# A change to a kernel

A Trainium2 kernel in raw Bass. Each change is traced through the code before it is run; then its result is given, and at the end why.

## The kernel

This version passes the check below. Parts that the changes do not touch are left out, as marked.

~~~python
import concourse.bass as bass
from concourse import mybir
from contextlib import ExitStack
F32 = mybir.dt.float32
I32 = mybir.dt.int32
BF16 = mybir.dt.bfloat16
F16 = mybir.dt.float16
ALU = mybir.AluOpType
ACT = mybir.ActivationFunctionType
AXX = mybir.AxisListType.X
ds = bass.ds
SP = mybir.EngineType.SP
DVE = mybir.EngineType.DVE
POOL = mybir.EngineType.Pool
def build(nc, x, src, dst, W1, b1, W2, b2, ln1_g, ln1_b, ln2_g, ln2_b, ei_w1, ei_b1, ei_w2, ei_b2,
          eu_w1, eu_b1, eu_w2, eu_b2, lne_g, lne_b, ew_w, ew_b, L1_W, L1_b, out):
    P = 128
    N, D = x.shape
    E = src.shape[0]
    NT = -(-N // P)
    NPAD = NT * P
    FULL = N // NT
    REST = N - FULL * NT
    SUB = 4
    GE = SUB * P
    U = 4
# ... lines 27 to 30 left out
    WIN = 32
    MAXR = N // WIN + 1
    NALL = NPAD + WIN
# ... lines 34 to 37 left out
    CW = 11
# ... lines 39 to 43 left out
    CELLS = NT * CW
    CN = CG * CW
    QG = G * GE // CGE
    assert SUB * SW == P and STEPS % 2 == 1 and SUB * HT <= 512
# ... lines 48 to 53 stand in the diff
    LN_EPS = 1e-5
    def done(i):
        return i + 1 + CREDIT
    ctx = ExitStack()
    with ctx:
        sb = lambda n, s, d=F32: ctx.enter_context(nc.sbuf_tensor(n, s, d))
        sem = lambda n: ctx.enter_context(nc.semaphore(n))
        dram = lambda n, s, d=F32: nc.dram_tensor(n, s, d, kind="Internal").ap()
        rel_d = dram("rel_d", (EPAD,))
        span_d = dram("span_d", (G,), I32)
        base_d = dram("base_d", (G,), I32)
        deg_d = dram("deg_d", (2, NPAD))
        srcp_d = dram("srcp_d", (EPAD,), BF16)
        kept_d = dram("kept_d", (G, P, SUB * D))
        cbase_d = dram("cbase_d", (QG,), I32)
        cspan_d = dram("cspan_d", (QG,), I32)
# ... lines 70 to 78 stand in the diff
        area = counts_sb[:, NT * D:2 * NT * D]
        counts = counts_sb[:, :].bitcast(BF16).rearrange("p (b t n) -> p b t n", b=2, t=NT)
        big = area[:, :].rearrange("p (t d) -> p t d", d=D)
        rows_first = counts_sb[:, 0:2 * U * SUB * (ED + D)].rearrange("p (s u j f) -> p s u j f", s=2, u=U, j=SUB)
        rows_again = counts_sb[:, 0:2 * U * SUB * (PR + D)].rearrange("p (s u j f) -> p s u j f", s=2, u=U, j=SUB)
        assert 2 * U * SUB * (ED + D) <= NT * D and 2 * U * SUB * (PR + D) <= 2 * NT * D and WE <= P
# ... lines 85 to 101 left out
        pieces = sb("pieces", [P, 3 * NT * D // 2 + 2 * 2 * (P + CELLS + 1) // 2])
# ... lines 103 to 108 left out
        o6 = GE
# ... lines 110 to 115 left out
        parts = pieces[:, o6:o6 + 2 * U * D].rearrange("p (s f) -> p s f", s=2)
        o6 += 2 * U * D
        folded = pieces[:, o6:o6 + 2 * U * SW].rearrange("p (s w) -> p s w", s=2)
        o6 += 2 * U * SW
        junk = pieces[:, o6:o6 + U * SUB * HT].rearrange("p (j t) -> p j t", j=U * SUB)
        o6 += U * SUB * HT
# ... lines 122 to 128 stand in the diff
        s_off = sb("s_off", [P, 1])
        wd = sb("wd", [P, U * SUB])
        wr = sb("wr", [P, U * SUB])
        acc = sb("acc", [P, NALL])
        rel = sb("rel", [P, K])
        ew = sb("ew", [P, K])
        rawz = sb("rawz", [P, K])
        tmpb = sb("tmpb", [P, K])
        idx = sb("idx", [P, 2, U * SUB], I32)
        o_idx = 3 * NT * D // 2 - K
        idx_all = pieces[:, o_idx:o_idx + K].bitcast(I32)
# ... lines 140 to 146 stand in the diff
        zw16 = sb("zw16", [P, U * SUB])
        zl16 = sb("zl16", [P, U * SUB])
# ... lines 149 to 151 left out
        tT = pieces[:, o5:o5 + U * GE].rearrange("p (u e) -> p u e", u=U)
        o5 += U * GE
        te = pieces[:, o9:o9 + 2 * SUB * ED].rearrange("p (s j f) -> p s j f", s=2, j=SUB)
# ... lines 155 to 161 stand in the diff
        staged_sums = sb("staged_sums", [P, 2, CN])
        iota_row0 = sb("iota_row0", [P, WIN])
        iota_row = sb("iota_row", [P, WIN])
        iota_i = sb("iota_i", [P, WIN], I32)
# ... lines 166 to 171 stand in the diff
        s1 = sb("s1", [P, NT])
        s2 = sb("s2", [P, NT])
# ... lines 174 to 203 left out
        pb = lambda n: ctx.enter_context(nc.psum_tensor(n, [P, 512], F32))
        pt = [pb("pt0"), pb("pt1")]
        pu = [pb("pu0"), pb("pu1")]
        pz = [pb("pz0"), pb("pz1")]
        pd = [pb("pd0"), pb("pd1")]
        s_load = sem("loaded")
        s_store = sem("stored")
# ... lines 211 to 216 left out
        s_win = [[sem(f"window_in{s}_{u}") for u in range(U)] for s in range(2)]
        s_hotT = sem("hotT_ready")
        s_hot = sem("hot_ready")
        s_t = sem("t_done")
# ... lines 221 to 248 left out
        s_consts = sem("constants_made")
# ... lines 250 to 261 left out
        s_tab = sem("table_tiles_ready")
# ... lines 263 to 273 left out
        s_split = sem("third_piece_made")
        s_code = sem("codes_made")
        s_upper = sem("upper_half_marked")
        s_stats2 = sem("x_statistics")
        s_var2 = sem("x_variance")
# ... lines 279 to 291 stand in the diff
            nc.gpsimd.sem_clear(range(all_sems[0].num, all_sems[0].num + len(all_sems)))
            nc.all_engine_barrier()
        def chain(eng, sm):
            n = [0]
            def link(ins):
                n[0] += 1
                ins.then_inc(sm, 1)
                eng.wait_ge(sm, n[0])
# ... lines 300 to 305 left out
        TB = GE // P
        CHUNKS = [(c * TB, min(TB, NT - c * TB)) for c in range(-(-NT // TB))]
        NC = len(CHUNKS)
        PIECES = [(0, 3 * TB), (3 * TB, 6 * TB), (6 * TB, 9 * TB), (9 * TB, NT)]
        piece_of = lambda t: min(t // (3 * TB), 3)
        LAST_OF = [3, 6, 9, NC]
# ... lines 312 to 317 left out
        ROUND = 1.5 * 2.0 ** 23
# ... lines 319 to 343 left out
        zeros = stage[0:WIN, :, :].rearrange("p s d -> p (s d)")
# ... lines 345 to 358 left out
        with nc.Block() as block:
            @block.gpsimd
            def _(pool):
# ... lines 362 to 371 left out
                nc.gpsimd.iota(iota_i[:, :], pattern=[[1, WIN]], base=0, channel_multiplier=0).then_inc(s_pool, 1)
                nc.gpsimd.iota(iota_c[:, :], pattern=[[0, 1]], base=-ED, channel_multiplier=1).then_inc(s_pool, 1)
                nc.gpsimd.iota(cells_i, pattern=[[1, CELLS + 1]], base=1, channel_multiplier=0).then_inc(s_pool, 1)
                nc.gpsimd.iota(parts_i, pattern=[[1, P]], base=0, channel_multiplier=0).then_inc(s_pool, 1)
                nc.gpsimd.iota(sw_i, pattern=[[1, SW], [0, U * SUB]], base=0, channel_multiplier=0).then_inc(s_pool, 1)
# ... lines 377 to 382 stand in the diff
                def rows_in(rows_i, given, s_):
                    m = GP // 16 * 16
# ... lines 385 to 390 left out
                for k, (a, b) in enumerate(PIECES):
                    x_parts(sp, x, a, b, s_x[k], True)
# ... lines 393 to 400 stand in the diff
                sp.dma_start(rel_d.rearrange("(p e) -> p e", p=GP), gdst).then_inc(s_store, 16)
                sp.wait_ge(s_relq, 6 + QS)
                sp.dma_start(cbase_d.rearrange("(p q) -> p q", p=GP), cint[:, 0:QS]).then_inc(s_store, 16)
# ... lines 404 to 407 left out
                rows_of = lambda d_: d_.rearrange("(p t) f -> p t f", t=NT)
                for k, (a, b) in enumerate(PIECES):
                    sp.wait_ge(s_norm, LAST_OF[k])
# ... lines 411 to 422 stand in the diff
                    act.dma_start(d_, s_).then_inc(s_weights, 16)
                load(w_pq[:, 0:ED], ei_w1[0:D, :])
# ... lines 425 to 437 left out
                def root(k):
                    a, b = PIECES[k]
                    act.wait_ge(s_var, 4 * k + 4)
                    nc.scalar.activation(var[:, a:b], var[:, a:b], ACT.Sqrt, bias=eps_ln[:, 0:1]).then_inc(s_sqrt, 1)
                def normalize(c):
                    a, n = CHUNKS[c]
                    act.wait_ge(s_scaled, 2 * piece_of(a) + 2)
                    for t in range(a, a + n):
                        last = nc.scalar.activation(h_sb[:, t, :], x_sb[:, t, :], ACT.Relu,
                                                    bias=shift0[:, t:t + 1], scale=rstd[:, t:t + 1])
                    last.then_inc(s_norm, 1)
                def fetch(c):
# ... lines 450 to 453 left out
                    nc.scalar.activation(turned[:, c % 2, 0:n * P], pt[c % 2][:, 0:n * P], ACT.Copy).then_inc(s_turned, 1)
# ... lines 455 to 479 left out
            def _(pe):
# ... lines 481 to 488 left out
                def project(c):
                    a, n = CHUNKS[c]
                    pe.wait_ge(s_turned, c + 1)
                    if c >= 2:
                        pe.wait_ge(s_tab, c - 1)
# ... lines 494 to 517 left out
                nc.tensor.transpose(pd[0][0:ED, 256:256 + P], wv[:, 0:ED], ident[:, :]).then_inc(s_t, 1)
# ... lines 519 to 527 left out
                mm(pd[1][:, 140:142], ones[:, :], prod[:, :]).then_inc(s_t, 1)
            @block.vector
            def _(dve):
# ... lines 531 to 538 left out
                nc.vector.tensor_copy(sw_ids.rearrange("p w c -> p (w c)"), sw_i).then_inc(s_consts, 1)
                nc.vector.tensor_scalar(neg_p[0:HP, :], iota_c[0:HP, :], float(ED), -1.0, ALU.add, ALU.mult)
                nc.vector.tensor_scalar(neg_p[HP:P, :], iota_c[HP:P, :], float(ED - HP), -1.0, ALU.add, ALU.mult)
# ... lines 542 to 547 stand in the diff
                v = gdst.rearrange("p (u e) -> p u e", u=U)
                rel_link(nc.vector.tensor_reduce(gmin, v, axis=AXX, op=ALU.min))
                rel_link(nc.vector.tensor_reduce(gmax, v, axis=AXX, op=ALU.max))
                for u in range(U):
                    rel_link(nc.vector.tensor_scalar(v[:, u, :], v[:, u, :], gmin[:, u:u + 1], None, ALU.subtract))
                rel_link(nc.vector.tensor_tensor(gmax, gmax, gmin, ALU.subtract))
# ... lines 554 to 578 left out
                def biased(c):
                    a, n = CHUNKS[c]
                    dve.wait_ge(s_proj, c + 1)
                    nc.vector.tensor_tensor(big[:, a:a + n, :], pu[c % 2][:, 0:n * P].rearrange("p (t f) -> p t f", f=P),
                                            pq_bias[:, :].unsqueeze(1).broadcast_to([P, n, P]), ALU.add).then_inc(s_tab, 1)
# ... lines 584 to 588 left out
                dve.wait_ge(s_consts, 1)
# ... lines 590 to 630 left out
                nc.vector.tensor_tensor(lvec[:, 3:4], lvec[:, 0:1], lvec[:, 2:3], ALU.mult).then_inc(s_dve, 1)
# ... lines 632 to 637 left out
                dve.wait_ge(s_t, 1)
# ... lines 639 to 641 left out
                dve.wait_ge(s_t, 2)
# ... lines 643 to 666 left out
        def reset_windows(clear_weights=False, clear_rows=0):
            with nc.Block() as block:
# ... lines 669 to 671 left out
                    sp.wait_ge(s_load, 16)
                @block.vector
# ... lines 674 to 679 stand in the diff
                    if clear_rows:
                        nc.vector.memset(acc[0:clear_rows, 0:NPAD], 0.0)
            end_stage()
# ... lines 683 to 688 stand in the diff
            sp.dma_start(kept_d[ds(it * U + u, 1), :, :].rearrange("o p (j d) -> (o p) j d", d=D),
                         rows[:, par, u, :, keep:keep + D]).then_inc(s_keep[par][u], 16)
        def gather_rows(pool, rows, table, width, free):
            def step(it, par, k, first):
# ... lines 693 to 696 left out
                nc.gpsimd.tensor_copy(idx[:, par, :], idx_all[:, ds(it * U * SUB, U * SUB)]).then_inc(s_idx, 1)
# ... lines 698 to 716 left out
        def bases_of(eng, it):
            return nc.values_load_multi_w_load_instructions(
                base_sb[0:1, ds(it * U, U)], engines=(eng,), min_val=0, max_val=NALL - WIN)[1]
# ... lines 720 to 727 stand in the diff
                def _(sp):
                    def windows_of(it, par, k, u, firsts):
# ... lines 730 to 738 stand in the diff
                            windows_of(it, par, 0, u, firsts)
                    def step(it, par, k):
                        firsts = bases_of(SP, it + 1)
                        for u in range(U):
                            keep_rows(sp, rows, it - 1, 1 - par, k - 1 + par, u, width)
                            sp.wait_ge(used, done((it - 1) * U + u))
                            windows_of(it + 1, 1 - par, k + par, u, firsts)
                    first_windows(0, 0)
                    first_windows(1, 1)
# ... lines 748 to 754 stand in the diff
                    step(STEPS - 2, 1, STEPS // 2 - 1)
                    for u in range(U):
                        keep_rows(sp, rows, STEPS - 2, 1, STEPS // 2 - 1, u, width)
# ... lines 758 to 764 stand in the diff
                @block.gpsimd
                def _(pool):
                    gather_rows(pool, rows, gtab, width + D, used)
                @block.vector
# ... lines 769 to 778 stand in the diff
                        if update:
                            dve.wait_ge(s_z, done(i))
                            z = pz[u % 2][:, 0:SUB * (ED + 1)].rearrange("p (j f) -> p j f", f=ED + 1)
# ... lines 782 to 784 left out
                        else:
# ... lines 786 to 788 left out
                            nc.vector.tensor_tensor(te[:, u % 2, :, :], rows[:, par, u, :, 0:ED], q, ALU.add
                                                    ).then_inc(s_t, 1)
                            dve.wait_ge(s_t, done(i))
                            nc.vector.scalar_tensor_tensor(te[:, u % 2, :, :].rearrange("p j f -> p (j f)"),
                                                           te[:, u % 2, :, :].rearrange("p j f -> p (j f)"), 0.0,
                                                           wl4[:, :, :].rearrange("p j f -> p (j f)"),
                                                           ALU.max, ALU.mult).then_inc(s_relu, 1)
# ... lines 796 to 799 left out
                    def link(it, k, ins):
                        ins.then_inc(s_dve, 1)
                        dve.wait_ge(s_dve, it * LINKS + k)
# ... lines 803 to 819 left out
                    def hot_of(it):
                        dve.wait_ge(s_sum, done(it * U - 1))
                        nc.vector.tensor_tensor(
                            hot[:, :, :], iota_row[:, :].unsqueeze(2).broadcast_to([P, WIN, U * SUB]),
                            rel[:, ds(it * U * SUB, U * SUB)].unsqueeze(1).broadcast_to([P, WIN, U * SUB]),
                            ALU.is_equal).then_inc(s_hot, 1)
# ... lines 826 to 836 left out
                    def step(it, par, k, behind, last):
                        if behind > 1:
                            keep_weights(it - 2)
                            firsts = bases_of(DVE, it - 2)
                        for u in range(U):
# ... lines 842 to 851 left out
                            if behind > 0 and update and u == 1:
                                scale(it - 1)
                        if update:
                            variance(it)
                    for s_ in (s_zcp, s_hot, s_kept, s_acc) + ((s_hotT,) if update else (s_t, s_relu)):
                        dve.sem_inc(s_, CREDIT)
# ... lines 858 to 864 stand in the diff
                    step(1, 1, 0, 1, False)
                    with dve.Fori(0, (STEPS - 3) // 2) as q:
# ... lines 867 to 869 left out
                    if update:
                        scale(STEPS - 1)
                    for it in (STEPS - 2, STEPS - 1):
                        keep_weights(it)
                        firsts = bases_of(DVE, it)
# ... lines 875 to 879 left out
                def _(pe):
                    def t_of(it, par, k, u):
# ... lines 882 to 890 left out
                        for j in range(SUB):
                            nc.tensor.matmul(pu[u % 2][:, j * P:(j + 1) * P], rows[:, par, u, j, ED:PR],
                                             ident[:, :], start=(j == 0), stop=False, is_transpose=True,
# ... lines 894 to 905 stand in the diff
                        pe.wait_ge(s_urelu if update else s_relu, done(i))
                        pe.wait_ge(s_zcp, done(i - 2))
                        for j in range(SUB):
                            if update:
                                o = pz[u % 2][:, j * (ED + 1):(j + 1) * (ED + 1)]
                                nc.tensor.matmul(o, tT[0:WE, u, j * P:(j + 1) * P], wz[0:WE, :], start=True, stop=False)
# ... lines 912 to 927 left out
                    def q_of(it, par, k, u):
                        i = it * U + u
                        pe.wait_ge(s_hotT, done(i))
                        pe.wait_ge(s_zcp, done(i - 2))
# ... lines 932 to 939 stand in the diff
                            if not update:
                                q_of(it, par, k, u)
# ... lines 942 to 968 left out
                def _(act):
                    for s_ in (s_sig,) + ((s_relu, s_urelu) if update else (s_hotT, s_sq)):
# ... lines 971 to 984 stand in the diff
                        nc.scalar.activation(v16[:, :], v16[:, :], ACT.Sqrt, bias=eps_ln[:, 0:1]).then_inc(s_sqrt, 1)
                    def weights_of(it):
                        if update:
# ... lines 988 to 992 left out
                        nc.scalar.activation(wts[:, :, :, 0], zl16[:, :].rearrange("p (u j) -> p u j", u=U),
                                             ACT.Sigmoid, bias=(zb if update else ewl)[:, 0:1],
                                             scale=-1.0 if update else 1.0).then_inc(s_sig, 1)
                    def relus(it, u):
                        i = it * U + u
                        act.wait_ge(s_t, done(i))
# ... lines 999 to 1002 left out
                        nc.scalar.activation(uT[:, u % 2, :], pu[u % 2][:, :], ACT.Relu,
                                             bias=eub1[:, 0:1]).then_inc(s_urelu, 1)
# ... lines 1005 to 1041 left out
        def sum_kept_round(x_again=False):
# ... lines 1043 to 1058 left out
            with nc.Block() as block:
                @block.sync
                def _(sp):
                    def load(it, par):
                        for q in range(PAIRS):
                            sp.wait_ge(s_sq, done(it * PAIRS + q - 2 * PAIRS))
                            for h in range(2):
                                sp.dma_start(srcp_row[h * HP:(h + 1) * HP, par * PAIRS + q, :],
                                             srcp_d[ds((it * U + 2 * q + h) * GE, GE)].rearrange("(o e) -> o e", o=1)
                                             .broadcast_to([HP, GE])).then_inc(s_win[par][q], 16)
# ... lines 1069 to 1084 left out
                def _(act):
# ... lines 1086 to 1088 left out
                    def one_hots(it, par, k):
                        for q in range(PAIRS):
                            n = it * PAIRS + q
                            slot = par * PAIRS + q
                            act.wait_ge(s_win[par][q], 32 * (k + 1))
                            act.wait_ge(s_oh, done(n - 1))
                            nc.scalar.activation(dist, srcp_row[:, slot, :], ACT.Square,
                                                 bias=neg_p[:, 0:1]).then_inc(s_sq, 1)
                            act.wait_ge(s_sq, done(n))
                            act.wait_ge(s_look, looked_to(2 * (n - 2 * PAIRS) + 1))
                            nc.scalar.activation(hotp[:, slot, :], dist, ACT.Relu,
                                                 bias=1.0, scale=-1.0).then_inc(s_oh, 1)
# ... lines 1101 to 1167 left out
                def _(dve):
# ... lines 1169 to 1172 left out
                    def window_hits(it):
                        dve.wait_ge(s_hot, done(it - 1))
                        nc.vector.tensor_tensor(win_hit, sw_ids,
                                                rel_h[:, ds(it * NS, NS)].unsqueeze(1).broadcast_to([P, SW, NS]),
                                                ALU.is_equal).then_inc(s_hit, 1)
# ... lines 1178 to 1187 left out
                    def weigh(it):
                        dve.wait_ge(s_pick, done(it * U + U - 1))
                        nc.vector.tensor_tensor(wr[:, :], wd[:, :], ew[:, ds(it * NS, NS)], ALU.mult).then_inc(s_w, 1)
                    def hot_of(it, par):
# ... lines 1192 to 1194 left out
                        nc.vector.tensor_tensor(hotw[:, par, :, :], win_hit,
                                                wr[:, :].unsqueeze(1).broadcast_to([P, SW, NS]),
                                                ALU.mult).then_inc(s_hot, 1)
# ... lines 1198 to 1205 left out
                def _(pool):
# ... lines 1207 to 1209 left out
                    def step(it, par, k, before, left):
                        pool.wait_ge(s_staged, done(it))
                        firsts = bases_of(POOL, it)
# ... lines 1213 to 1226 left out
        def count_round():
# ... lines 1228 to 1230 left out
            with nc.Block() as block:
# ... lines 1232 to 1286 left out
                def _(act):
# ... lines 1288 to 1297 left out
                    def stage_sums(b, par):
                        act.wait_ge(s_prod, done(b))
                        act.wait_ge(s_acc, done((b - 2) * CG + CG - 1 + CG))
                        nc.scalar.activation(staged_sums[:, par, :], pz[par][:, 0:CN], ACT.Copy).then_inc(s_staged, 1)
# ... lines 1302 to 1315 left out
                def _(pool):
                    pool.sem_inc(s_acc, CREDIT + CG)
                    def batch(b, par):
                        pool.wait_ge(s_staged, done(b))
                        for g0 in range(0, CG, U):
                            n = min(U, CG - g0)
                            firsts = nc.values_load_multi_w_load_instructions(
# ... lines 1323 to 1356 left out
        def variance(dve, sm, h, lanes, mean_, gap_, var_):
# ... lines 1358 to 1360 left out
            nc.vector.tensor_tensor(gap_[:, a:b], me, mo, ALU.subtract).then_inc(sm, 1)
            dve.wait_ge(sm, 5 * h + 2)
            nc.vector.scalar_tensor_tensor(gap_[:, a:b], gap_[:, a:b], 0.25, gap_[:, a:b],
                                           ALU.mult, ALU.mult).then_inc(sm, 1)
            nc.vector.tensor_tensor(var_[:, a:b], ve, vo, ALU.add).then_inc(sm, 1)
            dve.wait_ge(sm, 5 * h + 4)
            nc.vector.scalar_tensor_tensor(var_[:, a:b], var_[:, a:b], 1.0 / D, gap_[:, a:b],
                                           ALU.mult, ALU.add).then_inc(sm, 1)
        def row_scales(dve, s_root, sm, h, mean_, var_, rstd_, shift_):
# ... lines 1370 to 1373 left out
            nc.vector.scalar_tensor_tensor(shift_[:, a:b], mean_[:, a:b], -0.5, rstd_[:, a:b],
                                           ALU.mult, ALU.mult).then_inc(sm, 1)
# ... lines 1376 to 1397 left out
        def copy_turned(act, c, turned_):
# ... lines 1399 to 1402 left out
            nc.scalar.activation(turned_[:, c % 2, 0:n * P], pu[c % 2][:, 0:n * P], ACT.Copy).then_inc(s_turned, 1)
# ... lines 1404 to 1420 left out
        def finish_first():
            both = counts_sb[:, 0:2 * NT * D].rearrange("p (t f) -> p t f", f=2 * D)
            staged_, turned_, _, lanes, (mean_, gap_, var_, rstd_, shift_, *_) = room(pieces)
            banks = [pz, pd]
            with nc.Block() as block:
# ... lines 1426 to 1430 left out
                def _(pe):
                    def project(c):
                        n = CHUNKS[c][1]
                        pe.wait_ge(s_turned, c + 1)
                        if c >= 2:
                            pe.wait_ge(s_tab, c - 1)
# ... lines 1437 to 1453 left out
                def _(dve):
                    def affine(c):
# ... lines 1456 to 1458 left out
                        nc.vector.tensor_tensor(v, v, bc_rows(2, n), ALU.mult).then_inc(s_aff, 1)
                        dve.wait_ge(s_aff, 2 * c + 1)
                        nc.vector.tensor_tensor(v, v, bc_rows(3, n), ALU.add).then_inc(s_aff, 1)
                    def take(c):
# ... lines 1463 to 1465 left out
                        nc.vector.tensor_copy(both[:, a:a + m, :], banks[c % 2][0][:, 0:m * 2 * D].rearrange(
                            "p (t f) -> p t f", f=2 * D)).then_inc(s_tab, 1)
# ... lines 1468 to 1491 left out
                def _(act):
                    def root(h):
                        a, b = HALVES[h]
                        act.wait_ge(s_var, 5 * h + 5)
                        nc.scalar.activation(var_[:, a:b], var_[:, a:b], ACT.Sqrt, bias=eps_ln[:, 0:1]).then_inc(s_sqrt, 1)
                    def normalize(c):
                        a, n = CHUNKS[c]
                        act.wait_ge(s_scaled, 2 if c < HALF else 4)
                        for t in range(a, a + n):
                            last = nc.scalar.activation(h_sb[:, t, :], h_sb[:, t, :], ACT.Identity,
                                                        bias=shift_[:, t:t + 1], scale=rstd_[:, t:t + 1])
# ... lines 1503 to 1528 left out
                def _(sp):
                    rows_of = lambda d_: d_.rearrange("(p t) f -> p t f", t=NT)
                    for k, (a, b) in enumerate(PIECES):
                        sp.wait_ge(s_aff, 2 * LAST_OF[k])
                        sp.dma_start(rows_of(tab_pr)[:, a:b, PR:PR + D], h_sb[:, a:b, :]).then_inc(s_store, 16)
# ... lines 1534 to 1540 stand in the diff
            staged_, turned_, rest_, lanes, (mean_, gap_, var_, rstd_, shift_, *_) = room(area)
            code = tmpb
            with nc.Block() as block:
                @block.gpsimd
                def _(pool):
# ... lines 1546 to 1548 left out
                    def rest_of(c):
                        a, n = CHUNKS[c]
                        pool.wait_ge(s_cast, c + 1)
                        if c >= 2:
                            pool.wait_ge(s_split, c - 1)
                        nc.gpsimd.tensor_tensor(tiles(rest_[:, c % 2, :], n), h_sb[:, a:a + n, :], h3[:, 0, a:a + n, :],
                                                ALU.subtract).then_inc(s_rest, 1)
                    def codes():
                        link = chain(pool, s_code)
                        pool.wait_ge(s_upper, 2)
# ... lines 1559 to 1573 left out
                def _(pe):
                    def project(c):
                        n = CHUNKS[c][1]
                        pe.wait_ge(s_turned, c + 1)
                        if c >= 2:
                            pe.wait_ge(s_tab, c - 1)
# ... lines 1580 to 1593 left out
                def _(dve):
                    def affine(c):
# ... lines 1596 to 1598 left out
                        nc.vector.tensor_tensor(v, v, bc_rows(4, n), ALU.mult).then_inc(s_aff, 1)
# ... lines 1600 to 1603 left out
                    def split(c):
                        a, n = CHUNKS[c]
                        dve.wait_ge(s_cast2, c + 1)
                        dve.wait_ge(s_upper, 2)
                        nc.vector.tensor_tensor(h3[:, 2, a:a + n, :], tiles(rest_[:, c % 2, :], n), h3[:, 1, a:a + n, :],
                                                ALU.subtract).then_inc(s_split, 1)
                    def own_part(c):
# ... lines 1611 to 1613 left out
                        nc.vector.tensor_tensor(h_sb[:, a:a + n, :], tiles(pz[c % 2], n), bc_rows(6, n),
                                                ALU.add).then_inc(s_tab, 1)
                    nc.vector.tensor_tensor(ew[:, :], idx_all, srct[:, :], ALU.subtract).then_inc(s_upper, 1)
                    nc.vector.tensor_scalar(code[:, :], srct[:, :], float(NT), None, ALU.is_ge).then_inc(s_upper, 1)
# ... lines 1618 to 1633 left out
                    dve.wait_ge(s_stats2, HALF)
# ... lines 1635 to 1643 left out
                    dve.wait_ge(s_stats2, NC)
# ... lines 1645 to 1653 left out
                def _(act):
                    def root(sm, done_, h):
                        a, b = HALVES[h]
                        act.wait_ge(sm, 5 * h + 5)
                        nc.scalar.activation(var_[:, a:b], var_[:, a:b], ACT.Sqrt, bias=eps_ln[:, 0:1]).then_inc(done_, 1)
                    def normalize(c):
                        a, n = CHUNKS[c]
                        act.wait_ge(s_scaled, 2 if c < HALF else 4)
                        for t in range(a, a + n):
                            last = nc.scalar.activation(h_sb[:, t, :], h_sb[:, t, :], ACT.Identity,
                                                        bias=shift_[:, t:t + 1], scale=rstd_[:, t:t + 1])
                        last.then_inc(s_norm, 1)
                    def rows_of_last(c):
                        a, n = CHUNKS[c]
                        act.wait_ge(s_scaled2, 2 if c < HALF else 4)
                        for t in range(a, a + n):
                            last = nc.scalar.activation(h_sb[:, t, :], x_sb[:, t, :], ACT.Relu,
                                                        bias=shift_[:, t:t + 1], scale=rstd_[:, t:t + 1])
                        last.then_inc(s_norm2, 1)
                        act.wait_ge(s_norm2, c + 1)
                        nc.scalar.activation(h3[:, 0, a:a + n, :], h_sb[:, a:a + n, :], ACT.Copy).then_inc(s_cast, 1)
                    def second_piece(c):
                        a, n = CHUNKS[c]
                        act.wait_ge(s_rest, c + 1)
                        act.wait_ge(s_upper, 1)
# ... lines 1679 to 1707 left out
                def _(sp):
                    sp.dma_start(rel[:, :], cell_d).then_inc(s_load, 16)
                    sp.dma_start(base_sb[:, :], cbase_d.rearrange("(o g) -> o g", o=1)).then_inc(s_load, 16)
                    for k, (a, b) in enumerate(PIECES):
                        sp.wait_ge(s_aff, 2 * LAST_OF[k])
                        sp.dma_start(x_d.rearrange("(p t) d -> p t d", t=NT)[:, a:b, :], x_sb[:, a:b, :]).then_inc(s_store, 16)
                    sp.wait_ge(s_store, 16 * len(PIECES))
                    sp.wait_ge(s_load, 32)
            end_stage()
        def finish_last():
            staged_ = room(pieces)[0]
            norms, scales_ = s1, s2
            with nc.Block() as block:
# ... lines 1721 to 1729 left out
                def _(dve):
# ... lines 1731 to 1748 left out
                    def add_x(c):
# ... lines 1750 to 1752 left out
                        nc.vector.tensor_tensor(x_sb[:, a:a + n, :], x_sb[:, a:a + n, :], big[:, a:a + n, :],
                                                ALU.add).then_inc(s_tab, 1)
# ... lines 1755 to 1767 left out
                def _(act):
                    act.preload_act_table(ACT.Sqrt)
                    def square(c):
                        a, n = CHUNKS[c]
                        act.wait_ge(s_aggs, c + 1)
                        nc.scalar.activation(h_sb[:, a:a + n, :], big[:, a:a + n, :], ACT.Square).then_inc(s_sq, 1)
# ... lines 1774 to 1800 left out
        def transpose_project(source, weight=None, width=D, into=None, add=False, to_acc=False):
            TB = GE // P
# ... lines 1803 to 1961 left out
~~~

## The check

Each version is built for the chip and then run in the instruction-level simulator with its race detector on. The run must end, and the outputs must be finite and agree with the reference within bounds. A version can fail by a data race, a semaphore race, a deadlock, NaN or inf, wrong values, a read of memory that it has not written, or a refusal by the build. The simulator fills memory that was never written with NaN and refuses most reads of bytes that still belong to an earlier tile. The race detector takes semaphore waits and drains, with what follows from them, as order. Queue order serves between TensorE's matmuls and transposes, except in the row-tile case below; on another engine it does not order a compute instruction's write after an earlier compute instruction's read, whatever the distance. It also counts as data races, when nothing orders them, two engines on one PSUM bank and 32-partition quadrant, reads included; two matmuls from different row tiles of one tiling mode into one bank and quadrant; and two Pool instructions in which different Q7 cores both read or both write the same 16 partitions, the cores being counted from each operand's start partition. A wait on an engine's compute instruction covers its earlier compute instructions. Most reads of SBUF or PSUM bytes last written under another tensor's name are refused, padding included.

## Change 1, to the kernel above

~~~diff
--- before.py
+++ after.py
@@ -48,6 +48,7 @@
     assert CB * CG <= QG and CB % 2 == 1 and CG % 2 == 0 and CGE <= 256
     ED = ei_w2.shape[0]
     WE = ED + WIN
+    TRI = 3 * WIN
     PR = ED + D
     K = G * SUB
     CREDIT = 4
@@ -70,9 +71,9 @@
         cell_d = dram("cell_d", (P, K))
         x_d = dram("x_d", (NPAD, D))
         tab_p = dram("tab_p", (NPAD, ED + D))
-        tab_q = dram("tab_q", (NALL, ED))
+        tab_q = dram("tab_q", (NALL, 3, ED), BF16)
         tab_pr = dram("tab_pr", (NPAD, PR + D))
-        tab_qs = dram("tab_qs", (NALL, PR))
+        tab_s = dram("tab_s", (NALL, D))
         counts_sb = sb("counts", [P, NT * CN])
         x_sb = counts_sb[:, 0:NT * D].rearrange("p (t d) -> p t d", d=D)
         h_sb = sb("h_sb", [P, NT, D])
@@ -122,7 +123,7 @@
         o5 = 0
         rel_rows = pieces[:, o5:o5 + 2 * U * GE].rearrange("p (s u e) -> p s u e", s=2, u=U)
         o5 += 2 * U * GE
-        rel_row = rel_rows[ED:WE, :, :, :]
+        rel_row = rel_rows[0:TRI, :, :, :]
         srct = sb("srct", [P, K])
         iota_t = sb("iota_t", [P, HT])
         neg_p = sb("neg_p", [P, 1])
@@ -140,7 +141,8 @@
         o9 = 3 * NT * D // 2
         hot = pieces[:, o9:o9 + U * SUB * WIN].rearrange("p (w c) -> p w c", w=WIN)
         o9 += U * SUB * WIN
-        win = tmpb[:, 0:2 * U * PR].rearrange("p (s u f) -> p s u f", s=2, u=U)
+        win = tmpb[:, 0:2 * U * D].rearrange("p (s u f) -> p s u f", s=2, u=U)
+        win3 = tmpb[0:TRI, 2 * U * D:2 * U * D + U * ED].bitcast(BF16).rearrange("p (s u f) -> p s u f", s=2, u=U)
         wu = sb("wu", [ED, D])
         wts = sb("wts", [P, U, SUB, 2])
         st16 = sb("st16", [P, U * SUB, 6])
@@ -155,7 +157,10 @@
         o9 += 2 * SUB * ED
         uT = pieces[:, o5:o5 + 2 * GE].rearrange("p (s e) -> p s e", s=2)
         o5 += 2 * GE
-        assert o5 <= o_idx and o6 <= o_idx and o9 <= 3 * NT * D // 2 + 2 * P + 2 * (CELLS + 1) and 2 * U * PR <= K
+        hot3 = pieces[0:TRI, o5:o5 + GE].bitcast(BF16).rearrange("p (s e) -> p s e", s=2)
+        o5 += GE
+        hotT3 = tT[0:TRI, :, 0:GE // 2].bitcast(BF16)
+        assert o5 <= o_idx and o6 <= o_idx and o9 <= 3 * NT * D // 2 + 2 * P + 2 * (CELLS + 1) and 2 * U * D + U * ED <= K
         base_sb = sb("base_sb", [1, QG], I32)
         cell_ids = sb("cell_ids", [P, CELLS + 1], F16)
         part_ids = sb("part_ids", [P, P], BF16)
@@ -166,6 +171,10 @@
         iota_c = sb("iota_c", [P, 1], I32)
         iota_col0 = sb("iota_col0", [P, 1])
         iota_col = sb("iota_col", [P, 1])
+        iota_third0 = sb("iota_third0", [P, 1])
+        iota_third = sb("iota_third", [P, 1])
+        q_parts = sb("q_parts", [P, 2, SUB, 3, ED], BF16)
+        q_rest = sb("q_rest", [P, 2, SUB, ED])
         ident = sb("ident", [P, P])
         neg_top = sb("neg_top", [1, 1])
         rounds_sb = sb("rounds_sb", [1, 6], I32)
@@ -279,13 +288,16 @@
         s_sqrt2 = sem("x_roots")
         s_scaled2 = sem("x_scales")
         s_norm2 = sem("x_normalized")
+        s_part = sem("q_part_made")
+        s_parted = [sem(f"q_parts_stored{k}") for k in range(2)]
         all_sems = [s_load, s_store, s_pool, s_dve, s_act, s_pe, s_idx, *sum(s_gat, []), *sum(s_win, []), s_hotT, s_hot, s_t,
                     s_relu, s_u, s_urelu, s_z, s_zcp, s_sum, s_acc, s_stage, s_sig, s_sqrt, s_kept,
                     *sum(s_keep, []), s_sq, s_oh, s_look, s_pick, s_w, s_hit, s_built, s_count, s_prod, s_staged, s_fold, s_pads, s_dsts, s_srcs, *s_x,
                     s_weights, s_consts, s_bias, s_rel, s_relq, s_srcq, s_span, s_stats, s_var, s_scaled, s_norm, s_turn,
                     s_turned, s_proj, s_tab, s_col, s_cols,
                     s_aggr, s_aggs, s_gelu, s_aff, s_tab2, s_xb, s_cast, s_cast2, s_rest,
-                    s_split, s_code, s_upper, s_stats2, s_var2, s_sqrt2, s_scaled2, s_norm2]
+                    s_split, s_code, s_upper, s_stats2, s_var2, s_sqrt2, s_scaled2, s_norm2,
+                    s_part, *s_parted]
         assert sorted(s.num for s in all_sems) == list(range(all_sems[0].num, all_sems[0].num + len(all_sems)))
         def end_stage():
             nc.gpsimd.dma_reset()
@@ -377,6 +389,23 @@
                 pool.wait_ge(s_pool, 7)
                 nc.gpsimd.affine_select(out=ident[:, :], in_=ident[:, :], compare_op=ALU.not_equal, fill=1.0,
                                         base=0, pattern=[[-1, P]], channel_multiplier=1).then_inc(s_pool, 1)
+                def three_parts(c):
+                    a, n = CHUNKS[c]
+                    q = big[:, a:a + n, ED:2 * ED]
+                    rest = q_rest[:, c % 2, 0:n, :]
+                    to = [q_parts[:, c % 2, 0:n, k, :] for k in range(3)]
+                    pool.wait_ge(s_tab, c + 1)
+                    if c >= 2:
+                        pool.wait_ge(s_parted[c % 2], 16 * (c // 2))
+                    nc.gpsimd.tensor_copy(to[0], q).then_inc(s_part, 1)
+                    pool.wait_ge(s_part, 4 * c + 1)
+                    nc.gpsimd.tensor_tensor(rest, q, to[0], ALU.subtract).then_inc(s_part, 1)
+                    pool.wait_ge(s_part, 4 * c + 2)
+                    nc.gpsimd.tensor_copy(to[1], rest).then_inc(s_part, 1)
+                    pool.wait_ge(s_part, 4 * c + 3)
+                    nc.gpsimd.tensor_tensor(to[2], rest, to[1], ALU.subtract).then_inc(s_part, 1)
+                for c in range(NC):
+                    three_parts(c)
             @block.sync
             def _(sp):
                 sp.wait_ge(s_pads, 3)
@@ -393,8 +422,9 @@
                     if k == 0:
                         rows_in(gsrc_i, src, s_srcs)
                 sp.wait_ge(s_pads, 4)
-                sp.dma_start(tab_q[NPAD:NALL, :], zeros[:, 0:ED]).then_inc(s_store, 16)
-                sp.dma_start(tab_qs[NPAD:NALL, :], zeros[:, 0:PR]).then_inc(s_store, 16)
+                sp.dma_start(tab_q[NPAD:NALL, :, :], zeros[:, 0:3 * ED // 2].bitcast(BF16).rearrange("p (k f) -> p k f", k=3)
+                             ).then_inc(s_store, 16)
+                sp.dma_start(tab_s[NPAD:NALL, :], zeros[:, 0:D]).then_inc(s_store, 16)
                 sp.wait_ge(s_rel, 6 + U)
                 sp.dma_start(base_d.rearrange("(p u) -> p u", p=GP), gint[:, 0:U]).then_inc(s_store, 16)
                 sp.dma_start(span_d.rearrange("(p u) -> p u", p=GP), gint[:, U:2 * U]).then_inc(s_span, 16)
@@ -411,12 +441,18 @@
                     sp.dma_start(rows_of(tab_p)[:, a:b, ED:ED + D], h_sb[:, a:b, :]).then_inc(s_store, 16)
                     sp.wait_ge(s_tab, LAST_OF[k])
                     sp.dma_start(rows_of(tab_p)[:, a:b, 0:ED], big[:, a:b, 0:ED]).then_inc(s_store, 16)
-                    sp.dma_start(rows_of(tab_q[0:NPAD, :])[:, a:b, :], big[:, a:b, ED:2 * ED]).then_inc(s_store, 16)
+                    for c in range(0 if k == 0 else LAST_OF[k - 1], LAST_OF[k]):
+                        c0, n = CHUNKS[c]
+                        sp.wait_ge(s_part, 4 * c + 4)
+                        sp.dma_start(tab_q[0:NPAD, :, :].rearrange("(p t) k f -> p t k f", t=NT)[:, c0:c0 + n, :, :],
+                                     q_parts[:, c % 2, 0:n, :, :]).then_inc(s_parted[c % 2], 16)
                 sp.wait_ge(s_srcq, 7)
                 sp.dma_start(srcp_d.rearrange("(p e) -> p e", p=GP), gsrcp).then_inc(s_store, 16)
                 sp.wait_ge(s_cols, 4 * NF)
                 sp.dma_start(cell_d, cell_cols[:, :]).then_inc(s_store, 16)
-                sp.wait_ge(s_store, 16 * (4 + 1 + 12 + 2))
+                sp.wait_ge(s_parted[0], 16 * ((NC + 1) // 2))
+                sp.wait_ge(s_parted[1], 16 * (NC // 2))
+                sp.wait_ge(s_store, 16 * (4 + 1 + 8 + 2))
             @block.scalar
             def _(act):
                 def load(d_, s_):
@@ -542,6 +578,10 @@
                 nc.vector.tensor_reduce(fold, ident[:, :].rearrange("p (j w) -> p w j", w=SW), axis=AXX, op=ALU.add)
                 nc.vector.tensor_copy(iota_row0[:, :], iota_i[:, :])
                 nc.vector.tensor_copy(iota_col0[:, :], iota_c[:, :])
+                nc.vector.tensor_scalar(iota_third0[:, :], iota_c[:, :], float(ED - 1), 1.0 / 3.0, ALU.add, ALU.mult
+                                        ).then_inc(s_consts, 1)
+                dve.wait_ge(s_consts, 2)
+                nc.vector.tensor_scalar(iota_third0[:, :], iota_third0[:, :], ROUND, ROUND, ALU.add, ALU.subtract)
                 rel_link = chain(dve, s_rel)
                 dve.wait_ge(s_dsts, 48)
                 rel_link(nc.vector.tensor_copy(gdst, gdst_i))
@@ -674,6 +714,7 @@
                 def _(dve):
                     nc.vector.tensor_copy(iota_row[:, :], iota_row0[:, :])
                     nc.vector.tensor_copy(iota_col[:, :], iota_col0[:, :])
+                    nc.vector.tensor_copy(iota_third[:, :], iota_third0[:, :])
                     nc.vector.memset(s_off[:, :], 0.0)
                     if clear_weights:
                         nc.vector.memset(ew[:, :], 0.0)
@@ -683,6 +724,7 @@
         def next_windows(dve, link):
             link(nc.vector.tensor_scalar(iota_row[:, :], iota_row[:, :], float(WIN), None, ALU.add))
             link(nc.vector.tensor_scalar(iota_col[:, :], iota_col[:, :], float(WIN), None, ALU.add))
+            link(nc.vector.tensor_scalar(iota_third[:, :], iota_third[:, :], float(WIN), None, ALU.add))
             link(nc.vector.tensor_scalar(base_sb[:, 0:G], base_sb[:, 0:G], WIN, NPAD, ALU.add, ALU.min))
         def keep_rows(sp, rows, it, par, k, u, keep):
             sp.wait_ge(s_gat[par][u], 16 * SUB * (k + 1))
@@ -720,8 +762,9 @@
         def edge_round(update):
             width = PR if update else ED
             rows = rows_again if update else rows_first
-            gtab, wtab = (tab_pr, tab_qs) if update else (tab_p, tab_q)
+            gtab = tab_pr if update else tab_p
             used = s_u if update else s_t
+            LOADED = 48 if update else 32
             LINKS = 8
             with nc.Block() as block:
                 @block.sync
@@ -730,9 +773,11 @@
                         i = it * U + u
                         sp.dma_start(rel_row[:, par, u, :],
                                      rel_d[ds(i * GE, GE)].rearrange("(o e) -> o e", o=1)
-                                     .broadcast_to([WIN, GE])).then_inc(s_win[par][u], 16)
-                        sp.dma_start(win[ED:WE, par, u, 0:width], wtab[ds(firsts[u], WIN), :]
+                                     .broadcast_to([TRI, GE])).then_inc(s_win[par][u], 16)
+                        sp.dma_start(win3[:, par, u, :], tab_q[ds(firsts[u], WIN), :, :].rearrange("w k f -> (w k) f")
                                      ).then_inc(s_win[par][u], 16)
+                        if update:
+                            sp.dma_start(win[ED:WE, par, u, :], tab_s[ds(firsts[u], WIN), :]).then_inc(s_win[par][u], 16)
                     def first_windows(it, par):
                         firsts = bases_of(SP, it)
                         for u in range(U):
@@ -748,7 +793,6 @@
                     if not update:
                         rows_of = lambda d_: d_.rearrange("(p t) f -> p t f", t=NT)
                         sp.dma_start(rows_of(tab_pr)[:, :, 0:ED], big[:, :, 0:ED]).then_inc(s_store, 16)
-                        sp.dma_start(rows_of(tab_qs[0:NPAD, :])[:, :, 0:ED], big[:, :, ED:2 * ED]).then_inc(s_store, 16)
                     with sp.Fori(0, (STEPS - 3) // 2) as q:
                         step(2 * q + 1, 1, q)
                         step(2 * q + 2, 0, q + 1)
@@ -758,7 +802,7 @@
                     for u in range(U):
                         keep_rows(sp, rows, STEPS - 1, 0, STEPS // 2, u, width)
                     if not update:
-                        sp.wait_ge(s_store, 32)
+                        sp.wait_ge(s_store, 16)
                     for u in range(U):
                         sp.wait_ge(s_keep[0][u], 16 * (STEPS // 2 + 1))
                         sp.wait_ge(s_keep[1][u], 16 * (STEPS // 2))
@@ -769,10 +813,13 @@
                 def _(dve):
                     def hotT_of(it, par, k, u):
                         i = it * U + u
-                        dve.wait_ge(s_win[par][u], 32 * (k + 1))
+                        dve.wait_ge(s_win[par][u], LOADED * (k + 1))
+                        dve.wait_ge(s_t, done(i - 2))
+                        nc.vector.tensor_scalar(hot3[:, u % 2, :], rel_row[:, par, u, :],
+                                                iota_third[0:TRI, 0:1], None, ALU.is_equal)
                         dve.wait_ge(s_z, done(i - U))
                         nc.vector.tensor_scalar(
-                            tT[ED:WE, u, :], rel_row[:, par, u, :],
+                            tT[ED:WE, u, :], rel_rows[ED:WE, par, u, :],
                             iota_col[ED:WE, 0:1], None, ALU.is_equal).then_inc(s_hotT, 1)
                     def take_z(it, par, u):
                         i = it * U + u
@@ -858,7 +905,7 @@
                     if update:
                         for s in range(2):
                             for u in range(U):
-                                nc.vector.tensor_copy(win[0:ED, s, u, ED:PR], wu[:, :])
+                                nc.vector.tensor_copy(win[0:ED, s, u, :], wu[:, :])
                         hotT_of(0, 0, 0, 0)
                         hotT_of(0, 0, 0, 1)
                     step(0, 0, 0, 0, False)
@@ -894,12 +941,12 @@
                                              skip_group_check=True)
                         pe.wait_ge(s_hotT, done(i))
                         pe.nop(nofuse=True)
-                        nc.tensor.matmul(pt[u % 2][0:ED, :], win[ED:WE, par, u, 0:ED], tT[ED:WE, u, :],
+                        nc.tensor.matmul(pt[u % 2][0:ED, :], win3[:, par, u, :], hot3[:, u % 2, :],
                                          start=False, stop=True, skip_group_check=True).then_inc(s_t, 1)
                     def u_of(it, par, u):
                         i = it * U + u
                         pe.wait_ge(s_relu, done(i))
-                        nc.tensor.matmul(pu[u % 2][:, :], win[0:WE, par, u, ED:PR], tT[0:WE, u, :],
+                        nc.tensor.matmul(pu[u % 2][:, :], win[0:WE, par, u, :], tT[0:WE, u, :],
                                          start=False, stop=True, skip_group_check=True).then_inc(s_u, 1)
                     def z_of(it, u):
                         i = it * U + u
@@ -932,8 +979,8 @@
                         pe.wait_ge(s_gat[par][u], 16 * SUB * (k + 1))
                         pe.nop(nofuse=True)
                         for j in range(SUB):
-                            last = nc.tensor.matmul(pz[u % 2][:, j * ED:(j + 1) * ED], tT[ED:WE, u, j * P:(j + 1) * P],
-                                                    win[ED:WE, par, u, 0:ED], start=True, stop=True)
+                            last = nc.tensor.matmul(pz[u % 2][:, j * ED:(j + 1) * ED], hotT3[:, u, j * P:(j + 1) * P],
+                                                    win3[:, par, u, :], start=True, stop=True)
                         last.then_inc(s_z, 1)
                     def step(it, par, k, first, last):
                         for u in range(U):
@@ -971,14 +1018,14 @@
                         act.sem_inc(s_, CREDIT)
                     def hotT_by_distance(it, par, k, u):
                         i = it * U + u
-                        apart = uT[ED:WE, u % 2, :]
-                        act.wait_ge(s_win[par][u], 32 * (k + 1))
+                        apart = uT[0:TRI, u % 2, :]
+                        act.wait_ge(s_win[par][u], LOADED * (k + 1))
                         act.wait_ge(s_hotT, done(i - 2))
-                        nc.scalar.activation(apart, rel_row[:, par, u, :], ACT.Square, bias=iota_col[ED:WE, 0:1],
+                        nc.scalar.activation(apart, rel_row[:, par, u, :], ACT.Square, bias=iota_third[0:TRI, 0:1],
                                              scale=-1.0).then_inc(s_sq, 1)
                         act.wait_ge(s_sq, done(i))
                         act.wait_ge(s_z, done(i - U))
-                        nc.scalar.activation(tT[ED:WE, u, :], apart, ACT.Relu,
+                        nc.scalar.activation(hotT3[:, u, :], apart, ACT.Relu,
                                              bias=1.0, scale=-1.0).then_inc(s_hotT, 1)
                     def root_of(it):
                         act.wait_ge(s_dve, it * LINKS + 4)
@@ -1534,7 +1581,7 @@
                         sp.wait_ge(s_tab, LAST_OF[k])
                         sp.wait_ge(s_tab2, min(LAST_OF[k], NC - 1))
                         sp.dma_start(rows_of(tab_pr)[:, a:b, ED:PR], both[:, a:b, 0:D]).then_inc(s_store, 16)
-                        sp.dma_start(rows_of(tab_qs[0:NPAD, :])[:, a:b, ED:PR], both[:, a:b, D:2 * D]).then_inc(s_store, 16)
+                        sp.dma_start(rows_of(tab_s[0:NPAD, :])[:, a:b, :], both[:, a:b, D:2 * D]).then_inc(s_store, 16)
                     sp.wait_ge(s_store, 16 * 3 * len(PIECES))
             end_stage()
         def finish_second():
~~~

### Trace

1. Hunks in order.
   - `TRI = 3 * WIN` = 96.
   - `tab_q` becomes (NALL, 3, ED) BF16, and `tab_qs` becomes `tab_s` (NALL, D).
   - `rel_row` takes partitions 0:96.
   - `win` shrinks and `win3` is added, both in `tmpb`. `hot3` and `hotT3` are added in `pieces`, with a new assert.
   - New SBUF: `iota_third0`, `iota_third`, `q_parts`, `q_rest`. New semaphores: `s_part` and two `s_parted`.
   - Pool gains `three_parts`. SP stores the zero tails, then `q_parts` per chunk, with new final counts.
   - DVE builds `iota_third0`. `reset_windows` and `next_windows` treat `iota_third`.
   - `edge_round`: three loads per window in update (`LOADED`), one store less, `hot3` under a wait on `s_t`, matmuls on `win3`, `uT[0:TRI]` on ScalarE.
   - `finish_first` stores to `tab_s`.

2. Shapes. `pu[...]` with `f=P` is added into `big`, so D = 128. `pq_bias` spans both halves, so ED = 64, PR = 192 and WE = 96 = TRI. Thus `rel_rows[ED:WE]` lies inside the 96 loaded partitions. `win` takes `tmpb` columns 0:1024. `win3` takes 1024:1280, which is 512 bf16 = 2·4·64. The views are disjoint and keep the name `tmpb`.

3. Does `pieces` still hold everything? `o5` = 4096 + 2048 + 1024 + 512 = 7680, and it must not pass `o_idx` = 192·NT − K. The kept assert `2 * U * SUB * (ED + D) <= NT * D` gives 6144 <= 128·NT, so NT >= 48. The old `2 * U * PR <= K` gives K >= 1536. At NT = 48 and K = 1536 the new bound is met exactly. N and E are not printed, so this stays a small risk of refusal. The new tensors add 3072 + 2048 + 8 bytes per partition, and the total cannot be formed.

4. Is `iota_third0` floor(p/3)? `iota_c` = p − 64, and adding 63 and scaling gives (p−1)/3. For p = 0, 1, 2, 3 and 95 that is −1/3, 0, 1/3, 2/3 and 31.33; adding and subtracting ROUND gives 0, 0, 0, 1 and 31. The in-place second op follows `.then_inc(s_consts, 1)` and `dve.wait_ge(s_consts, 2)`. The printed earlier increment is DVE's own `sw_ids` copy, so 2 means both are done. The later `wait_ge(s_consts, 1)` still holds. The copy to `iota_third` comes in a later stage.

5. `three_parts`, chunk 0. Pool waits `s_tab` >= 1, copies `q` to bf16, waits `s_part` >= 1, subtracts into `rest`, waits 2, copies, waits 3, subtracts into `to[2]`. SP waits 4 and stores, raising `s_parted[0]` to 16.
   - Chunk 2: Pool first waits `s_parted[0]` >= 16.
   - Chunk 3: `s_parted[1]` >= 16. A middle chunk, 6: `s_parted[0]` >= 48, after chunks 0, 2 and 4.
   - Can `q_rest` be written while `to[2]` of chunk c−2 still reads it? The `s_parted` wait follows SP's wait on `4 * c + 4`, so that read is done.
   - Each Q7 core meets only its own partitions, every operand starting at 0. All operands are SBUF, which Pool may touch.

6. Can two stores on one `s_parted` be in flight together? The chunk c+2 store needs `s_part` from work that waited for the chunk c store. It cannot.
   Can Pool and SP block each other? SP reaches chunk 0 after `s_norm` and `s_tab` >= 3, neither of which depends on Pool's later chunks. In piece 1, `s_tab` >= 6 comes from DVE, and no printed DVE wait takes `s_part`. The cycle does not form.

7. Final counts. Each piece now adds two `s_store` stores in place of three, so 12 becomes 8 and 4 + 1 + 8 + 2 fits. The `s_parted` waits are ceil(NC/2) and floor(NC/2) stores, matching even and odd chunks. `edge_round` loses one store, and 32 becomes 16. `finish_first` still has three per piece.

8. Who writes the tables? `tab_q` rows 0:NPAD come from all chunks. The tail comes from `zeros[:, 0:96]`, viewed as 192 bf16 = 3·64, dtype unchanged. `tab_s` gets its tail in the first stage and the rest in `finish_first`, before update reads it. The update round formerly used a copy of `big`'s q half, and `tab_q` holds the same values in three pieces.
   Row order `"w k f -> (w k) f"` puts partition 3w+k on row w, matching floor(p/3). Three bf16 pieces carry the fp32 value, and a one-hot of 0 and 1 is exact in bf16.

9. Window loads in update. The three DMAs raise `s_win[par][u]` by 48, and DVE waits 48·(k+1): 48 at k = 0, 96 at k = 1. The first round gives 32. The next set is issued only after `sp.wait_ge(used, done((it - 1) * U + u))`. In update that is `s_u`: `u_of` waits on relu, which waits on `s_t`, whose matmul waited on `s_hotT`. So the DVE reads of `rel_row` and the PE reads of `win3` precede it. The `hot3` instruction has no increment but stands before the `tT` one, and a wait on that covers it.

10. `hot3` reuse. At i = 0 the wait is done(−2) = 3, at i = 2 done(0) = 5, at i = 3 done(1) = 6. ScalarE's `wait_ge(s_t, done(i))` with one increment per `t_of` shows that `s_t` carries the credit of 4, though the PE line giving it is left out. Slot u%2 is rewritten only after `t_of(i-2)` has finished reading it.
    Does this wait close a cycle? DVE makes hotT 0 and 1 before the loop, and `t_of(0)` and `t_of(1)` need only those, the gathers and earlier relus. For hotT i+2 DVE needs `t_of(i)`, which its z for i needs anyway. The exact call place is in left-out lines, so a small doubt remains. The printed dependencies close no cycle.

11. Matmuls. `t_of` has `win3` [96, 64] against `hot3` [96, 512], both bf16, out `pt[u % 2][0:ED, :]`, 512 fp32, one bank. It accumulates without start after the transposes. The Trainium skill's PSUM page states that fp32 transposes set the written bits, so the product is added. The row tile now starts at 0, like the transposes, so no second row tile writes this bank.
    `q_of` has `hotT3` [96, 128] against `win3` [96, 64]. Each 64-column slice is complete alone, so clearing bits between slices loses nothing.
    `u_of` keeps `win[0:WE]`: rows 0:64 from `wu`, 64:96 from `tab_s`.

12. ScalarE. `uT[0:TRI]` is squared distance, then 1 − d² through Relu into bf16: 1 at zero distance, else 0. Slot reuse waits on `s_hotT` done(i−2), and `tT` reuse on `s_z` done(i−4). `hotT3` spans 256 fp32 columns = 512 bf16 per u. Its bitcast keeps a contiguous last dimension.

13. `iota_third` advances with `iota_col` in `next_windows`, each link waiting for itself. Both are copied afresh in `reset_windows`.

14. No ordering or value fault is found. The riskiest access is the DVE write of `hot3` against the PE read two groups earlier, closed by `dve.wait_ge(s_t, done(i - 2))`. Remaining doubt lies in the layout assert with unseen K and NT, in SBUF room, and in the hidden call order of `hotT_of`. A pass is the forecast.

Verdict before the run: it passes the check (chance of passing: 75 in 100).

### Result

The version passed the check.

## Why change 1 passed

A near version failed with a semaphore race:

~~~text
SemaphoreRace: Pool (I-89) waits for semaphore $198 q_parts_stored >= 16, which can be met by SP (I-236) (incremented it to 16) and also by SP (I-238) (incremented it to 32): on hardware the wait may pass after either.
~~~

From that version to this one:

~~~diff
--- before.py
+++ after.py
@@ -290,5 +290,5 @@
         s_norm2 = sem("x_normalized")
         s_part = sem("q_part_made")
-        s_parted = sem("q_parts_stored")
+        s_parted = [sem(f"q_parts_stored{k}") for k in range(2)]
         all_sems = [s_load, s_store, s_pool, s_dve, s_act, s_pe, s_idx, *sum(s_gat, []), *sum(s_win, []), s_hotT, s_hot, s_t,
                     s_relu, s_u, s_urelu, s_z, s_zcp, s_sum, s_acc, s_stage, s_sig, s_sqrt, s_kept,
@@ -298,5 +298,5 @@
                     s_aggr, s_aggs, s_gelu, s_aff, s_tab2, s_xb, s_cast, s_cast2, s_rest,
                     s_split, s_code, s_upper, s_stats2, s_var2, s_sqrt2, s_scaled2, s_norm2,
-                    s_part, s_parted]
+                    s_part, *s_parted]
         assert sorted(s.num for s in all_sems) == list(range(all_sems[0].num, all_sems[0].num + len(all_sems)))
         def end_stage():
@@ -397,5 +397,5 @@
                     pool.wait_ge(s_tab, c + 1)
                     if c >= 2:
-                        pool.wait_ge(s_parted, 16 * (c - 1))
+                        pool.wait_ge(s_parted[c % 2], 16 * (c // 2))
                     nc.gpsimd.tensor_copy(to[0], q).then_inc(s_part, 1)
                     pool.wait_ge(s_part, 4 * c + 1)
@@ -446,10 +446,11 @@
                         sp.wait_ge(s_part, 4 * c + 4)
                         sp.dma_start(tab_q[0:NPAD, :, :].rearrange("(p t) k f -> p t k f", t=NT)[:, c0:c0 + n, :, :],
-                                     q_parts[:, c % 2, 0:n, :, :]).then_inc(s_parted, 16)
+                                     q_parts[:, c % 2, 0:n, :, :]).then_inc(s_parted[c % 2], 16)
                 sp.wait_ge(s_srcq, 7)
                 sp.dma_start(srcp_d.rearrange("(p e) -> p e", p=GP), gsrcp).then_inc(s_store, 16)
                 sp.wait_ge(s_cols, 4 * NF)
                 sp.dma_start(cell_d, cell_cols[:, :]).then_inc(s_store, 16)
-                sp.wait_ge(s_parted, 16 * NC)
+                sp.wait_ge(s_parted[0], 16 * ((NC + 1) // 2))
+                sp.wait_ge(s_parted[1], 16 * (NC // 2))
                 sp.wait_ge(s_store, 16 * (4 + 1 + 8 + 2))
             @block.scalar
~~~

The easiest place to break was the hand-back of the two `q_parts` slots from SP's stores to Pool. In `three_parts(c)` with `c >= 2`, Pool may overwrite slot `c % 2` only after the store of chunk c−2 has landed. `pool.wait_ge(s_parted[c % 2], 16 * (c // 2))` keeps that right. Chunk 2 waits for 16 on semaphore 0, which only chunk 0's store can supply, because chunk 2's own store waits for `s_part` 12, made after that wait.

The near version counted both slots on one semaphore. Its chunk 2 waited for 16 while the stores of chunks 0 and 1 could both be in flight. The message says so: `q_parts_stored >= 16` can be met by SP (I-236) or by SP (I-238). They raise it to 16 and to 32, so they are its first two stores, those of chunks 0 and 1.

The message reports the ambiguous wait, and the Trainium skill's DMA page gives the reason: where DMAs in flight together share a semaphore, a wait for less than their total does not prove the earlier one complete, since the later one's engine completions can fill the count while the earlier still reads its slot. A wait for the total, as on `s_store`, is sound. That hazard is real on the chip, where Pool could overwrite bytes still being stored. The final waits, `16 * ((NC + 1) // 2)` and `16 * (NC // 2)`, cover all even and odd chunks. No chip run was made.

The trace in hindsight. The forecast was right. Steps 5 and 6 decided it: the wait values 16, 16 and 48 for chunks 2, 3 and 6 recount correctly, and step 6 asked exactly whether two stores on one `s_parted` can be in flight together, closing it by the chain from `s_parted` through `s_part` to the next store. Step 3 rested on unprinted N and K and step 10 on the left-out call place of `hotT_of`; the pass settles that the layout assert, the SBUF room and that order hold for this case in the build and simulator.

To carry over. When a double-buffered slot is handed back by DMA completions, check whether stores of both slots can be in flight on one semaphore; if so, give each slot its own and recount both the reuse waits and the final waits.
